# A change to a kernel

A Trainium2 kernel in Tile for eight cores. Each change is traced through the code before it is run; then its result is given, and at the end why.

## The reference

~~~python
import numpy as np
import jax
import jax.numpy as jnp
def _softmax(x, axis=-1):
    return jax.nn.softmax(x, axis=axis)
def _gelu(x):
    return jax.nn.gelu(x, approximate=True)
def _silu(x):
    return jax.nn.silu(x)
def _sigmoid(x):
    return jax.nn.sigmoid(x)
def _layernorm(x, axis=-1, eps=1e-05):
    m = jnp.mean(x, axis=axis, keepdims=True)
    v = jnp.var(x, axis=axis, keepdims=True)
    return (x - m) / jnp.sqrt(v + eps)
def _scatter_add(tgt, idx, src, axis=0):
    return tgt.at[idx].add(src)
def _segment_sum(src, seg, n):
    return jax.ops.segment_sum(src, seg, n)
kernel_name = 'mk_xattn_ffn_d1_seqx_r4_b64dce'
def setup_float32(seed: int=0):
    np.random.seed(seed)
    _w = jnp.asarray
    def _rec_inputs():
        import jax
        import jax.numpy as jnp
        _rk = jax.random.key(0)
        x = -0.0002928 + 1 * jax.random.normal(jax.random.fold_in(_rk, 1), (8, 512, 256), jnp.float32)
        _lenS = 512 - jax.random.randint(jax.random.fold_in(_rk, 7), (8,), 0, max(1, 512 // 4) + 1, jnp.int32)
        _lenS2 = 512 - jax.random.randint(jax.random.fold_in(_rk, 8), (8,), 0, max(1, 512 // 4) + 1, jnp.int32)
        _ctx_1024P = jax.random.normal(jax.random.fold_in(_rk, 11), (8, 16, 256), jnp.float32)
        _ctx_1024c = jax.random.dirichlet(jax.random.fold_in(_rk, 511), 0.3 * jnp.ones((16,), jnp.float32), (8, 512))
        _ctx_1024t = jnp.einsum('bsk,bkd->bsd', _ctx_1024c, _ctx_1024P)
        _ctx_1024t = _ctx_1024t * jax.lax.rsqrt(jnp.mean(jnp.square(_ctx_1024t)) + 1e-12) * 0.953939
        ctx_1024 = -1.39393e-06 + 0.999914 * (_ctx_1024t + 0.3 * jax.random.normal(jax.random.fold_in(_rk, 611), (8, 512, 256), jnp.float32))
        return (x, ctx_1024)
    x, ctx_1024 = _rec_inputs()
    def _L0_xattn_setup():
        import jax, jax.numpy as jnp
        import numpy as np
        import math
        NUM_HEADS = 16
        SIZE = 256
        HEAD_SIZE = SIZE // NUM_HEADS
        B, S = (2, 512)
        def _split_heads(x):
            b, s, _ = x.shape
            return x.reshape(b, s, NUM_HEADS, HEAD_SIZE).transpose(0, 2, 1, 3)
        key = jax.random.key(0)
        ks = jax.random.split(key, 11)
        sc = 1.0 / math.sqrt(SIZE)
        inp = {'q': jax.random.normal(ks[0], (B, S, SIZE), dtype=jnp.float32), 'k': jax.random.normal(ks[1], (B, S, SIZE), dtype=jnp.float32), 'v': jax.random.normal(ks[2], (B, S, SIZE), dtype=jnp.float32), 'Wq': jax.random.normal(ks[3], (SIZE, SIZE), dtype=jnp.float32) * sc, 'bq': jax.random.normal(ks[4], (SIZE,), dtype=jnp.float32) * sc, 'Wk': jax.random.normal(ks[5], (SIZE, SIZE), dtype=jnp.float32) * sc, 'bk': jax.random.normal(ks[6], (SIZE,), dtype=jnp.float32) * sc, 'Wv': jax.random.normal(ks[7], (SIZE, SIZE), dtype=jnp.float32) * sc, 'bv': jax.random.normal(ks[8], (SIZE,), dtype=jnp.float32) * sc, 'Wo': jax.random.normal(ks[9], (SIZE, SIZE), dtype=jnp.float32) * sc, 'bo': jax.random.normal(ks[10], (SIZE,), dtype=jnp.float32) * sc}
        return inp
    _L0_xattn_all = _L0_xattn_setup()
    _L0_xattn_in = {k: v for k, v in _L0_xattn_all.items() if k in ('Wq', 'bq', 'Wk', 'bk', 'Wv', 'bv', 'Wo', 'bo')}
    del _L0_xattn_all
    def _L0_ffn_setup():
        import jax, jax.numpy as jnp
        import numpy as np
        NUM_GEMMS = 8
        HIDDEN = 256
        INTER = 1024
        key = jax.random.key(0)
        k_x, k_w1, k_b1, k_w2, k_b2 = jax.random.split(key, 5)
        x = jax.random.normal(k_x, (8, 512, HIDDEN), dtype=jnp.float32)
        s1 = 1.0 / np.sqrt(HIDDEN)
        s2 = 1.0 / np.sqrt(INTER)
        W1 = jax.random.uniform(k_w1, (NUM_GEMMS, INTER, HIDDEN), jnp.float32, -s1, s1)
        b1 = jax.random.uniform(k_b1, (NUM_GEMMS, INTER), jnp.float32, -s1, s1)
        W2 = jax.random.uniform(k_w2, (NUM_GEMMS, HIDDEN, INTER), jnp.float32, -s2, s2)
        b2 = jax.random.uniform(k_b2, (NUM_GEMMS, HIDDEN), jnp.float32, -s2, s2)
        return {'x': x, 'W1': W1, 'b1': b1, 'W2': W2, 'b2': b2}
    _L0_ffn_all = _L0_ffn_setup()
    _L0_ffn_in = {k: v for k, v in _L0_ffn_all.items() if k in ('W1', 'b1', 'W2', 'b2')}
    del _L0_ffn_all
    return {'x': x, 'ctx_1024': ctx_1024, 'L0_xattn_Wq': _L0_xattn_in['Wq'], 'L0_xattn_bq': _L0_xattn_in['bq'], 'L0_xattn_Wk': _L0_xattn_in['Wk'], 'L0_xattn_bk': _L0_xattn_in['bk'], 'L0_xattn_Wv': _L0_xattn_in['Wv'], 'L0_xattn_bv': _L0_xattn_in['bv'], 'L0_xattn_Wo': _L0_xattn_in['Wo'], 'L0_xattn_bo': _L0_xattn_in['bo'], 'L0_ffn_W1': _L0_ffn_in['W1'], 'L0_ffn_b1': _L0_ffn_in['b1'], 'L0_ffn_W2': _L0_ffn_in['W2'], 'L0_ffn_b2': _L0_ffn_in['b2']}
def reference_float32(x, ctx_1024, L0_xattn_Wq, L0_xattn_bq, L0_xattn_Wk, L0_xattn_bk, L0_xattn_Wv, L0_xattn_bv, L0_xattn_Wo, L0_xattn_bo, L0_ffn_W1, L0_ffn_b1, L0_ffn_W2, L0_ffn_b2):
    import jax
    import jax.numpy as jnp
    def _L0_xattn_ref(q, k, v, Wq, bq, Wk, bk, Wv, bv, Wo, bo):
        import jax, jax.numpy as jnp
        import numpy as np
        import math
        NUM_HEADS = 16
        SIZE = 256
        HEAD_SIZE = SIZE // NUM_HEADS
        B, S = (2, 512)
        def _split_heads(x):
            b, s, _ = x.shape
            return x.reshape(b, s, NUM_HEADS, HEAD_SIZE).transpose(0, 2, 1, 3)
        qh = _split_heads(q @ Wq.T + bq) / math.sqrt(HEAD_SIZE)
        kh = _split_heads(k @ Wk.T + bk)
        vh = _split_heads(v @ Wv.T + bv)
        scores = jnp.einsum('bhqd,bhkd->bhqk', qh, kh)
        attn = jax.nn.softmax(scores, axis=-1)
        ctx = jnp.einsum('bhqk,bhkd->bhqd', attn, vh)
        ctx = ctx.transpose(0, 2, 1, 3).reshape(q.shape[0], -1, SIZE)
        return ctx @ Wo.T + bo
    def _L0_ffn_ref(x, W1, b1, W2, b2):
        import jax, jax.numpy as jnp
        import numpy as np
        NUM_GEMMS = 8
        HIDDEN = 256
        INTER = 1024
        orig_shape = x.shape
        token_num = int(np.prod(orig_shape[:-1]))
        m = token_num // NUM_GEMMS
        xg = x.reshape(NUM_GEMMS, m, HIDDEN)
        h1 = jnp.einsum('gmh,goh->gmo', xg, W1) + b1[:, None, :]
        h2 = jnp.einsum('gmo,gho->gmh', h1, W2) + b2[:, None, :]
        return h2.reshape(orig_shape)
    x = x + _L0_xattn_ref(_layernorm(x, axis=-1), ctx_1024, ctx_1024, L0_xattn_Wq, L0_xattn_bq, L0_xattn_Wk, L0_xattn_bk, L0_xattn_Wv, L0_xattn_bv, L0_xattn_Wo, L0_xattn_bo)
    x = x + _L0_ffn_ref(_layernorm(x, axis=-1), L0_ffn_W1, L0_ffn_b1, L0_ffn_W2, L0_ffn_b2)
    return x
_drawn_inputs = setup_float32
def setup_float32(seed=0):
    import zlib
    import numpy as np
    out = dict(_drawn_inputs(seed))
    spreads = {}
    factors = {'L0_xattn_bq': 4.595, 'L0_xattn_bk': 8.0, 'L0_ffn_b1': 3.302, 'L0_ffn_b2': 3.791}
    for name, (base, spread) in spreads.items():
        noise = np.random.default_rng([zlib.crc32(name.encode()), seed]).standard_normal(out[name].shape)
        drawn = base * np.exp(spread * noise) if base else spread * noise
        out[name] = jnp.asarray(drawn.astype(out[name].dtype))
    for name, factor in factors.items():
        out[name] = (out[name] * factor).astype(out[name].dtype)
    return out
def setup_inputs():
    return {k: jnp.asarray(v).astype(jnp.bfloat16) for k, v in setup_float32(0).items()}
def reference(**inputs):
    out = reference_float32(**{k: v.astype(jnp.float32) for k, v in inputs.items()})
    return jax.tree.map(lambda v: v.astype(jnp.bfloat16), out)
~~~

## The kernel

This version passes the check below.

~~~python
from concourse import bass, mybir
from concourse.replica_groups import get_cc_xor_peer_info
BF = mybir.dt.bfloat16
F32 = mybir.dt.float32
I32 = mybir.dt.int32
ACTF = mybir.ActivationFunctionType
ALU = mybir.AluOpType
AX = mybir.AxisListType
ET = mybir.EngineType
PE, ACT, DVE, POOL, SP = ET.PE, ET.Activation, ET.DVE, ET.Pool, ET.SP
NH, HD, S, D, DI = 16, 16, 512, 256, 1024
KT = 4
NC = 4
LN_EPS = 1e-5
HP = HD + 1
SAFE_SQ = -1.0
IF_SLOT = 13
RING = 48
def input_shard_spec():
    cores = ("core_a", "core_b", "hbm")
    return {
        "x": (cores, None, None),
        "ctx_1024": (cores, None, None),
        "L0_ffn_W1": (cores, None, None),
        "L0_ffn_b1": (cores, None),
        "L0_ffn_W2": (cores, None, None),
        "L0_ffn_b2": (cores, None),
    }
def kernel(tc, ins, outs):
    nc = tc.nc
    out = outs[0]
    x_d, ctx_d = ins["x"], ins["ctx_1024"]
    wq_d, wk_d, wv_d, wo_d = (ins["L0_xattn_W" + k] for k in "qkvo")
    bq_d, bk_d, bv_d, bo_d = (ins["L0_xattn_b" + k] for k in "qkvo")
    w1_d, b1_d, w2_d, b2_d = (ins["L0_ffn_" + k] for k in ("W1", "b1", "W2", "b2"))
    with (
        tc.sbuf_pool(name="sb", bufs=1) as sb,
        tc.sbuf_pool(name="wk", bufs=2) as wk,
        tc.psum_pool(name="ps", bufs=1) as ps,
    ):
        T = lambda shape, name, dt=BF: sb.tile(shape, dt, name=name)
        recv = [T([128, 7, D], f"recv{c}") for c in range(NC)]
        osb = [T([128, D], f"osb{c}") for c in range(NC)]
        bank = lambda n, k, name: ps.tile([128, n, 512], F32, name=name, offset=2048 * k)
        P = [ps.tile([128, 512], F32, name=f"p{k}", offset=2048 * k) for k in range(6)]
        pv = ps.tile([128, 512], F32, name="pv", offset=2048 * 6)
        m0 = ps.tile([128, 512], F32, name="m0", offset=2048 * 7)
        sc = [bank(3, 0, "sc0"), bank(3, 3, "sc1")]
        spare = NH * HP
        pvx = pv[:, spare:512]
        def bf(t):
            return t.bitcast(BF)
        ctxn, xn_nat = T([128, KT, D], "ctxn"), T([128, NC, D], "xn_nat")
        wqn, wkn, wvn, won = (T([128, 2, D], f"w{k}n") for k in "qkvo")
        w1n, w2n = T([128, 8, D], "w1n"), T([128, 2, DI], "w2n")
        brow = T([12, 128], "brow")
        b1r, bvr, bor = T([128, DI], "b1r"), T([128, D], "bvr"), T([128, D], "bor")
        ident, zer, blk = T([128, 128], "ident"), T([128, 512], "zer"), T([128, 4], "blk")
        wkT, wqT = T([128, 2, NH, 32], "wkT"), T([128, 2, NH, 32], "wqT")
        v_aug = T([128, KT, NH, HP], "v_aug")
        nhalf = T([128, NC], "nhalf", F32)
        ctxT, kT, qT = T([128, 2, S], "ctxT"), T([128, 4, S], "kT"), T([128, NC, 4, 128], "qT")
        bcol = T([128, 12], "bcol", F32)
        mv1, ve1, rs1 = T([128, NC, 2], "mv1", F32), T([128, NC], "ve1", F32), T([128, NC], "rs1", F32)
        xln, xT, xbT = T([128, NC, D], "xln"), T([128, NC, 2, 128], "xT"), T([128, NC, 2, 128], "xbT")
        wvT, w2T, weff = T([128, 2, D], "wvT"), T([128, 8, D], "w2T"), T([128, 2, D], "weff")
        cen = T([128, 256], "cen")
        wg = T([128, 2, 512], "wg")
        ri = T([128, 2, 512], "ri")
        beffb, beff = T([128, 2, 128], "beffb"), T([128, D], "beff", F32)
        xb = T([128, NC - 1, D], "xb", F32)
        ksq, qsq = T([128, 4, S], "ksq"), T([128, 4, S], "qsq")
        exu = T([128, RING, 512], "exu")
        cn = [T([128, NH, HD], f"cn{c}") for c in range(NC)]
        cT = [T([128, 2, 128], f"cT{c}") for c in range(NC)]
        flag, nm = T([1, 1], "flag", I32), T([128, 2], "nm")
        xv = x_d[0].rearrange("(p t) d -> p t d", t=NC)
        w3 = lambda w: w[:, :].rearrange("(o p) d -> p o d", p=128)
        row = lambda b: b.rearrange("(a d) -> a d", a=1)
        browp = brow[:].rearrange("r (j e) -> r j e", e=32)
        nc.sync.dma_start(out=xn_nat[:, 0, :], in_=xv[:, 0, :])
        nc.scalar.dma_start(out=wkn[:], in_=w3(wk_d))
        nc.sync.dma_start(out=ctxn[:], in_=ctx_d[0].rearrange("(p t) d -> p t d", t=KT))
        nc.vector.memset(zer[:], 0.0)
        nc.vector.memset(brow[:], 0.0)
        nc.gpsimd.memset(ident[:], 0.0)
        nc.gpsimd.affine_select(
            out=ident[:], in_=ident[:], compare_op=ALU.not_equal, fill=1.0, base=0,
            pattern=[[-1, 128]], channel_multiplier=1,
        )
        nc.vector.memset(browp[0:4, :, HD : HD + 1], 1.0)
        nc.sync.dma_start(out=wqn[:], in_=w3(wq_d))
        nc.scalar.dma_start(out=browp[0:4, :, 0:HD], in_=bk_d[:].rearrange("(g j d) -> g j d", j=4, d=HD))
        nc.sync.dma_start(out=browp[4:8, :, 0:HD], in_=bq_d[:].rearrange("(g j d) -> g j d", j=4, d=HD))
        for w in (wkT, wqT):
            for kb in range(2):
                nc.vector.memset(w[:, kb, :, :], 0.0)
        nc.gpsimd.memset(nhalf[:], -0.5)
        nc.sync.dma_start(out=xn_nat[:, 1:NC, :], in_=xv[:, 1:NC, :])
        nc.sync.dma_start(out=wvn[:], in_=w3(wv_d))
        nc.sync.dma_start(out=bvr[:], in_=row(bv_d[:]).to_broadcast([128, D]))
        nc.sync.dma_start(out=w2n[:], in_=w2_d[0].rearrange("(o p) d -> p o d", p=128))
        nc.sync.dma_start(out=brow[8:10, :], in_=bo_d[:].rearrange("(k p) -> k p", p=128))
        nc.sync.dma_start(out=brow[10:12, :], in_=b2_d[0].rearrange("(k p) -> k p", p=128))
        nc.sync.dma_start(out=w1n[:], in_=w1_d[0].rearrange("(k p) d -> p k d", p=128))
        nc.sync.dma_start(out=won[:], in_=w3(wo_d))
        nc.sync.dma_start(out=bor[:], in_=row(bo_d[:]).to_broadcast([128, D]))
        nc.sync.dma_start(out=b1r[:], in_=b1_d[0:1, :].to_broadcast([128, DI]))
        def tr(dst, src):
            p = src.shape[0]
            nc.tensor.transpose(dst, src, ident[0:p, 0:p])
        def warm(n, dst):
            w = dst.shape[-1]
            for _ in range(n):
                nc.tensor.matmul(dst, zer[:, 0:128], zer[:, 0:w], start=True, stop=True)
        def ln1_stats(c):
            st = wk.tile([128, 6], F32, name="st1")
            nc.vector.bn_stats(st[:], xn_nat[:, c, :])
            nc.vector.bn_aggr(mv1[:, c, :], st[:])
        def ln1_rstd(c0, c1):
            nc.vector.tensor_scalar(ve1[:, c0:c1], mv1[:, c0:c1, 1], LN_EPS, None, op0=ALU.add)
            nc.gpsimd.tensor_tensor(rs1[:, c0:c1], ve1[:, c0:c1], nhalf[:, c0:c1], op=ALU.pow)
        def ln1_apply(c):
            nc.vector.tensor_scalar(
                xln[:, c, :], xn_nat[:, c, :], mv1[:, c, 0:1], rs1[:, c : c + 1],
                op0=ALU.subtract, op1=ALU.mult,
            )
        def w_tr(dst, wn, o):
            for kb in range(2):
                tr(dst[:, kb * 128 : (kb + 1) * 128], wn[:, o, kb * 128 : (kb + 1) * 128])
        def w_evac(dst, o, src):
            nc.vector.tensor_copy(
                dst[:, :, 8 * o : 8 * o + 8, 0:HD], src.rearrange("p (k h d) -> p k h d", k=2, d=HD)
            )
        def w_tr4(dst, wn):
            for kb in range(2):
                for o in range(2):
                    tr(dst[:, kb * 256 + o * 128 : kb * 256 + (o + 1) * 128], wn[:, o, kb * 128 : (kb + 1) * 128])
        heads = lambda w, kb, g: w[:, kb, 4 * g : 4 * g + 4, :].rearrange("p h d -> p (h d)")
        def k_project(g, b, act=False):
            for kb in range(2):
                nc.tensor.matmul(b, heads(wkT, kb, g), ctxT[:, kb, :], start=kb == 0, stop=kb == 1)
            if act:
                nc.scalar.activation(kT[:, g, :], b, ACTF.Identity, bias=bcol[:, g : g + 1])
            else:
                nc.vector.tensor_scalar(kT[:, g, :], b, bcol[:, g : g + 1], None, op0=ALU.add)
        def q_mms(c, g, b):
            for kb in range(2):
                nc.tensor.matmul(
                    b[:, g * 128 : (g + 1) * 128], heads(wqT, kb, g), xT[:, c, kb, :], start=kb == 0, stop=kb == 1
                )
        def q_evac(c, g0, g1, b):
            nc.vector.tensor_tensor(
                qT[:, c, g0:g1, :], b[:, g0 * 128 : g1 * 128].rearrange("p (g t) -> p g t", t=128),
                bcol[:, 4 + g0 : 4 + g1].unsqueeze(2).to_broadcast([128, g1 - g0, 128]), op=ALU.add,
            )
        groups = [list(range(u, min(u + 3, NC * NH))) for u in range(0, NC * NH, 3)]
        NG = len(groups)
        def scores(i):
            for kt in range(KT):
                for s, u in enumerate(groups[i]):
                    c, h = divmod(u, NH)
                    g, j = divmod(h, 4)
                    r = slice(32 * j, 32 * j + HP)
                    nc.tensor.matmul(
                        sc[i % 2][:, s, kt * 128 : (kt + 1) * 128],
                        kT[r, g, kt * 128 : (kt + 1) * 128], qT[r, c, g, :],
                        start=True, stop=True,
                    )
        def expo(i):
            n, u = len(groups[i]), groups[i][0] % RING
            nc.scalar.activation(exu[:, u : u + n, :], sc[i % 2][:, 0:n, :], ACTF.Exp, scale=0.25)
        def pv_unit(u):
            h = u % NH
            for kt in range(KT):
                nc.tensor.matmul(
                    pv[:, h * HP : (h + 1) * HP], exu[:, u % RING, kt * 128 : (kt + 1) * 128],
                    v_aug[:, kt, h, :], start=kt == 0, stop=kt == KT - 1,
                )
        def norm(c, h0, h1, src=None, dst=None):
            n = h1 - h0
            src = pv[:, h0 * HP : h1 * HP] if src is None else src
            dst = cn[c][:, h0:h1, :] if dst is None else dst
            v = src.rearrange("p (h d) -> p h d", d=HP)
            rc = wk.tile([128, NH], F32, name="rc")
            nc.vector.reciprocal(rc[:, 0:n], v[:, :, HD])
            nc.vector.tensor_tensor(
                dst, v[:, :, 0:HD], rc[:, 0:n].unsqueeze(2).to_broadcast([128, n, HD]), op=ALU.mult
            )
        man = tc.manual_schedule(engines={PE, ACT, DVE, POOL})
        man.__enter__()
        warm(6, P[3][:])
        ln1_stats(0)
        ln1_rstd(0, 1)
        ct = [bf(P[0][:])[:, 0:512], bf(P[1][:])[:, 0:512]]
        for kb in range(2):
            for t in range(KT):
                tr(ct[kb][:, t * 128 : (t + 1) * 128], ctxn[:, t, kb * 128 : (kb + 1) * 128])
            nc.scalar.copy(ctxT[:, kb, :], ct[kb])
        ln1_apply(0)
        p2, p4 = bf(P[2][:]), bf(P[4][:])
        w_tr(p2[:, 0:256], wkn, 0)
        w_evac(wkT, 0, p2[:, 0:256])
        x_ps = bf(m0[:])
        for kb in range(2):
            tr(x_ps[:, kb * 128 : (kb + 1) * 128], xln[:, 0, kb * 128 : (kb + 1) * 128])
        nc.vector.tensor_copy(xT[:, 0, :, :], x_ps[:, 0:256].rearrange("p (k t) -> p k t", k=2))
        wq_ps = bf(pv[:])
        w_tr(wq_ps[:, 0:256], wqn, 0)
        w_evac(wqT, 0, wq_ps[:, 0:256])
        tr(p2[:, 0:8], brow[0:8, :])
        nc.scalar.copy(bcol[:, 0:8], p2[:, 0:8])
        for half, b in ((0, P[4]), (1, P[5])):
            for kb in range(2):
                nc.tensor.matmul(
                    b[:, 0:256], heads(wkT, kb, 0), ctxT[:, kb, half * 256 : (half + 1) * 256],
                    start=kb == 0, stop=kb == 1,
                )
        q_mms(0, 0, m0[:])
        for half, b in ((0, P[4]), (1, P[5])):
            nc.scalar.activation(
                kT[:, 0, half * 256 : (half + 1) * 256], b[:, 0:256], ACTF.Identity, bias=bcol[:, 0:1]
            )
        q_evac(0, 0, 1, m0[:])
        k_project(1, P[3][:], act=True)
        q_mms(0, 1, pv[:])
        q_evac(0, 1, 2, pv[:])
        w_tr(p4[:, 0:256], wkn, 1)
        w_tr(p4[:, 256:512], wqn, 1)
        w_evac(wkT, 1, p4[:, 0:256])
        w_evac(wqT, 1, p4[:, 256:512])
        outv = out[:, :, :].rearrange("b (p t) d -> t p b d", t=NC)
        def gather(cc, c):
            for arm in tc.SwitchCoreId([POOL, SP]):
                rank = arm.logical % 8
                if rank == 0:
                    total = 0
                    for r in range(1, 8):
                        base = (arm.logical % 128) + r
                        total += get_cc_xor_peer_info(base, r, node_id_4=arm.node_id_4).peer_dma_mask.bit_count()
                    nc.sync.dma_start(out=outv[c, :, 0, :], in_=osb[c][:])
                    if c == 0:
                        cc.wait_entry_barrier(synchronizes=[r[:] for r in recv])
                    cc.wait_inc(cc.sems[c], total, acquire=[recv[c][:]])
                    nc.sync.dma_start(out=outv[c, :, 1:8, :], in_=recv[c][:])
                else:
                    peer = get_cc_xor_peer_info(arm.logical % 128, rank, node_id_4=arm.node_id_4)
                    cc.remote_dma(
                        recv[c][:, rank - 1, :], osb[c][:], remote_sem=cc.sems[c],
                        pid=peer.peer_pid, routing_id=peer.peer_routing_id,
                        dma_engine_mask=peer.peer_dma_mask,
                    )
        def j_fill(n, dst):
            return lambda: warm(n, dst)
        def j_stats(c):
            return lambda: ln1_stats(c)
        def j_rstd(c0, c1):
            return lambda: ln1_rstd(c0, c1)
        def j_k(g, b):
            return lambda: k_project(g, b[:])
        def j_q0(b):
            def f():
                q_mms(0, 2, b[:])
                q_mms(0, 3, b[:])
                q_evac(0, 2, 4, b[:])
            return f
        def j_apply(c0, c1):
            def f():
                for c in range(c0, c1):
                    ln1_apply(c)
            return f
        def j_xt(c0, c1, b):
            def f():
                p = bf(b[:])
                for c in range(c0, c1):
                    for kb in range(2):
                        k = (c - c0) * 2 + kb
                        tr(p[:, k * 128 : (k + 1) * 128], xln[:, c, kb * 128 : (kb + 1) * 128])
                nc.vector.tensor_copy(
                    xT[:, c0:c1, :, :],
                    p[:, 0 : (c1 - c0) * 256].rearrange("p (c k t) -> p c k t", c=c1 - c0, k=2),
                )
            return f
        def j_q(c, b):
            def f():
                for g in range(4):
                    q_mms(c, g, b[:])
                q_evac(c, 0, 4, b[:])
            return f
        def j_wv(b):
            def f():
                p = bf(b[:])
                w_tr4(p, wvn)
                nc.vector.tensor_copy(wvT[:], p[:, 0:512].rearrange("p (k d) -> p k d", k=2))
            return f
        def j_v(half, b):
            def f():
                for t2 in range(2):
                    t = half * 2 + t2
                    for kb in range(2):
                        nc.tensor.matmul(
                            b[:, t2 * 256 : (t2 + 1) * 256], ctxT[:, kb, t * 128 : (t + 1) * 128], wvT[:, kb, :],
                            start=kb == 0, stop=kb == 1,
                        )
                nc.vector.tensor_tensor(
                    v_aug[:, half * 2 : half * 2 + 2, :, 0:HD],
                    b[:].rearrange("p (t h d) -> p t h d", t=2, d=HD),
                    bvr[:].rearrange("p (h d) -> p h d", d=HD).unsqueeze(1).to_broadcast([128, 2, NH, HD]),
                    op=ALU.add,
                )
            return f
        def j_w2(kh, b):
            def f():
                p = bf(b[:])
                for k in range(4):
                    for o in range(2):
                        kk = kh * 4 + k
                        tr(p[:, k * 256 + o * 128 : k * 256 + (o + 1) * 128], w2n[:, o, kk * 128 : (kk + 1) * 128])
                for k2 in range(2):
                    nc.vector.tensor_copy(
                        w2T[:, kh * 4 + 2 * k2 : kh * 4 + 2 * k2 + 2, :],
                        p[:, k2 * 512 : (k2 + 1) * 512].rearrange("p (k d) -> p k d", k=2),
                    )
            return f
        def j_weff(ib, kh, b):
            def f():
                for k in range(4 * kh, 4 * kh + 4):
                    nc.tensor.matmul(
                        b[:, ib * 256 : (ib + 1) * 256], w1n[:, k, ib * 128 : (ib + 1) * 128],
                        w2T[:, k, :], start=k == 0, stop=k == 7,
                    )
                if ib == 1 and kh == 1:
                    nc.vector.tensor_copy(weff[:], b[:].rearrange("p (k d) -> p k d", k=2))
            return f
        def j_wc(b):
            def f():
                for ib in range(2):
                    for kb in range(2):
                        z = 128 * (kb != ib)
                        nc.tensor.matmul(
                            b[:, ib * 256 : (ib + 1) * 256], cen[:, z : z + 128], weff[:, kb, :],
                            start=kb == 0, stop=kb == 1,
                        )
                nc.vector.tensor_copy(ri[:, :, 256:512], b[:].rearrange("p (k d) -> p k d", k=2))
            return f
        def j_wo(b):
            def f():
                p = bf(b[:])
                w_tr4(p, won)
                nc.vector.tensor_copy(wg[:, :, 0:256], p[:, 0:512].rearrange("p (k d) -> p k d", k=2))
            return f
        def j_g(b):
            def f():
                for ib in range(2):
                    for mk in range(2):
                        nc.tensor.matmul(
                            b[:, ib * 256 : (ib + 1) * 256], won[:, mk, ib * 128 : (ib + 1) * 128],
                            ri[:, mk, 256:512], start=mk == 0, stop=mk == 1,
                        )
                nc.vector.tensor_copy(wg[:, :, 256:512], b[:].rearrange("p (k d) -> p k d", k=2))
            return f
        def j_bc():
            p = bf(pvx)[:, 0:12]
            tr(p, brow[:])
            nc.vector.tensor_copy(bcol[:, 8:12], p[:, 8:12])
        def j_xb():
            nc.gpsimd.tensor_tensor(
                xb[:], xn_nat[:, 0 : NC - 1, :], bor[:].unsqueeze(1).to_broadcast([128, NC - 1, D]), op=ALU.add
            )
        bcs = T([128, 2], "bcs", F32)
        def j_bias(o):
            def f():
                junk = wk.tile([128, DI], BF, name="junk")
                nc.vector.tensor_tensor_reduce(
                    junk[:], w2n[:, o, :], b1r[:], 1.0, 0.0, ALU.mult, ALU.add, bcs[:, o : o + 1]
                )
            return f
        def j_bias2():
            nc.gpsimd.tensor_tensor(bcs[:], bcs[:], bcol[:, 10:12], op=ALU.add)
            nc.gpsimd.tensor_copy(beffb[:], bcs[:].unsqueeze(2).to_broadcast([128, 2, 128]))
        def j_beff():
            for o in range(2):
                b = pvx[:, 0:128]
                nc.tensor.matmul(b, beffb[:, o, :], ident[:], start=True, stop=True)
                nc.vector.tensor_copy(beff[:, o * 128 : (o + 1) * 128], b)
        def j_xbt(b):
            def f():
                p = bf(b[:])
                for kb in range(2):
                    for c in range(NC):
                        k = kb * NC + c
                        tr(p[:, k * 128 : (k + 1) * 128], xn_nat[:, c, kb * 128 : (kb + 1) * 128])
                for kb in range(2):
                    nc.vector.tensor_scalar(
                        xbT[:, :, kb, :], p[:, kb * 512 : (kb + 1) * 512].rearrange("p (c t) -> p c t", c=NC),
                        bcol[:, 8 + kb : 9 + kb], None, op0=ALU.add,
                    )
            return f
        def j_ksq(g0, g1):
            return lambda: nc.gpsimd.tensor_tensor(ksq[:, g0:g1], kT[:, g0:g1], kT[:, g0:g1], op=ALU.mult)
        def j_qsq(c0, c1):
            def f():
                q = qT[:, c0:c1].rearrange("p c g t -> p c (g t)")
                nc.gpsimd.tensor_tensor(qsq[:, c0:c1, :], q, q, op=ALU.mult)
            return f
        def j_n1(a, src):
            def f():
                for g in range(4):
                    for t in range(4):
                        k = a * 64 + (g * 4 + t) * 4
                        nc.tensor.matmul(
                            pvx[:, k : k + 4], src[:, g, t * 128 : (t + 1) * 128], blk[:], start=True, stop=True
                        )
                nc.vector.tensor_reduce(nm[:, a : a + 1], pvx[:, a * 64 : a * 64 + 64], axis=AX.X, op=ALU.max)
            return f
        def j_n2():
            p = bf(pvx)
            for a in range(2):
                tr(p[0:1, a * 128 : (a + 1) * 128], nm[:, a : a + 1])
            n2 = wk.tile([1, 2], F32, name="n2")
            nc.vector.tensor_reduce(
                n2[:], p[0:1, 0:256].rearrange("p (a n) -> p a n", a=2), axis=AX.X, op=ALU.max
            )
            nc.vector.tensor_scalar(
                flag[:], n2[:, 0:1], n2[:, 1:2], SAFE_SQ, op0=ALU.mult, op1=ALU.is_gt
            )
        def t_tr(c, kb, b):
            tr(b[:, kb * 128 : (kb + 1) * 128], cn[c][:, 8 * kb : 8 * kb + 8, :].rearrange("p h d -> p (h d)"))
        def j_t1(c, b):
            def f():
                for kb in range(2):
                    t_tr(c, kb, bf(b[:]))
                nc.vector.tensor_copy(cT[c][:], bf(b[:])[:, 0:256].rearrange("p (k t) -> p k t", k=2))
            return f
        def t_rstd(x2):
            st = wk.tile([128, 6], F32, name="st2")
            mv = wk.tile([128, 2], F32, name="mv2")
            rs = wk.tile([128, 1], F32, name="rs2")
            ve = wk.tile([128, 1], F32, name="ve2")
            nc.vector.bn_stats(st[:], x2)
            nc.vector.bn_aggr(mv[:], st[:])
            nc.vector.tensor_scalar(ve[:], mv[:, 1:2], LN_EPS, None, op0=ALU.add)
            nc.gpsimd.tensor_tensor(rs[:], ve[:], nhalf[:, 0:1], op=ALU.pow)
            return rs
        def t_last(c, b, rs, x2b):
            nc.vector.scalar_tensor_tensor(
                osb[c][:], b[:, 256:512], rs[:, 0:1], x2b[:], op0=ALU.mult, op1=ALU.add
            )
        pend = {}
        def j_t2(c, b):
            def f():
                for kb in range(2):
                    nc.tensor.matmul(b[:], cT[c][:, kb, :], wg[:, kb, :], start=kb == 0, stop=False)
                for kb in range(2):
                    nc.tensor.matmul(
                        b[:, 256:512], xbT[:, c, kb, :], ri[:, kb, 256:512], start=False, stop=kb == 1
                    )
                x2 = wk.tile([128, D], F32, name="x2")
                x2b = wk.tile([128, D], F32, name="x2b")
                nc.vector.tensor_tensor(x2[:], b[:, 0:256], xb[:, c, :], op=ALU.add)
                nc.gpsimd.tensor_tensor(x2b[:], x2[:], beff[:], op=ALU.add)
                pend[c] = (b, t_rstd(x2[:]), x2b)
            return f
        def j_t3(c, cc):
            def f():
                t_last(c, *pend[c])
                gather(cc, c)
            return f
        def row_max_shift():
            nmx = wk.tile([128, NH], F32, name="nmx")
            neg, qs = T([128, NH, 32], "neg"), T([128, 4, 128], "qs")
            nc.vector.memset(neg[:], 0.0)
            with tc.For_i(0, NC, 1) as c:
                qc = qT[:, bass.ds(c, 1), :, :].rearrange("p c g t -> p (c g) t")
                nc.vector.tensor_copy(qs[:], qc)
                for h in range(NH):
                    g, j = divmod(h, 4)
                    r = slice(32 * j, 32 * j + HD)
                    b = sc[1][:, h % 3, :]
                    nc.tensor.matmul(b, qs[r, g, :], kT[r, g, :], start=True, stop=True)
                    nc.vector.tensor_reduce(nmx[:, h : h + 1], b, axis=AX.X, op=ALU.max)
                nc.vector.tensor_scalar(neg[:, :, HD], nmx[:], -1.0, None, op0=ALU.mult)
                p = bf(sc[0][:, 0, :])
                for g in range(4):
                    tr(p[:, g * 128 : (g + 1) * 128], neg[:, 4 * g : 4 * g + 4, :].rearrange("p h d -> p (h d)"))
                nc.vector.tensor_tensor(qc, qs[:], p[:, 0:512].rearrange("p (g t) -> p g t", g=4), op=ALU.add)
        def redo(i):
            exv = exu[:].rearrange("p (c g j) (k q) -> p c g j k q", c=3, g=4, k=KT)
            ks, qs3 = T([128, S], "ks"), T([128, 3, 128], "qs3")
            vs, es = T([128, KT, 4, HP], "vs"), T([128, 2, 4, KT, 128], "es")
            vg = v_aug[:].rearrange("p t (g j) d -> p t g j d", j=4)
            with tc.For_i(0, 4, 1) as g:
                nc.vector.tensor_copy(ks[:], kT[:, bass.ds(g, 1), :].rearrange("p a s -> p (a s)"))
                nc.vector.tensor_copy(qs3[:], qT[:, 0:3, bass.ds(g, 1), :].rearrange("p c a t -> p c (a t)"))
                nc.vector.tensor_copy(vs[:], vg[:, :, bass.ds(g, 1), :, :].rearrange("p t a j d -> p t (a j) d"))
                for j in range(4):
                    r = slice(32 * j, 32 * j + HP)
                    for kp in range(2):
                        k = slice(2 * kp, 2 * kp + 2)
                        for k2 in range(2):
                            kt = 2 * kp + k2
                            nc.tensor.matmul(
                                sc[kp][:, k2, 0:384], ks[r, kt * 128 : (kt + 1) * 128], qs3[r, :, :],
                                start=True, stop=True,
                            )
                        src = sc[kp][:, 0:2, 0:384].rearrange("p k (c q) -> p k c q", c=3)
                        for c in range(3):
                            dst = es[:, c, j, k, :] if c < 2 else exv[:, c, bass.ds(g, 1), j, k, :].rearrange(
                                "p a k q -> p (a k) q"
                            )
                            nc.scalar.activation(dst, src[:, :, c, :], ACTF.Exp, scale=0.25)
                for c in range(2):
                    z = 4 * c * HP
                    for j in range(4):
                        for kt in range(KT):
                            nc.tensor.matmul(
                                m0[:, z + j * HP : z + (j + 1) * HP], es[:, c, j, kt, :], vs[:, kt, j, :],
                                start=kt == 0, stop=kt == KT - 1,
                            )
                for c in range(2):
                    cg = cn[c][:].rearrange("p (g j) d -> p g j d", j=4)
                    z = 4 * c * HP
                    norm(c, 0, 4, m0[:, z : z + 4 * HP], cg[:, bass.ds(g, 1), :, :].rearrange("p a j d -> p (a j) d"))
            scores(i + 1)
        with tc.collective(
            replica_groups=[list(range(8))], shared_outs=[r[:] for r in recv], sems=NC
        ) as cc:
            nc.vector.memset(v_aug[:, :, :, HD], 1.0)
            nc.gpsimd.memset(blk[:], 0.0)
            for j in range(4):
                nc.gpsimd.memset(blk[32 * j : 32 * j + HD, j : j + 1], 1.0)
            nc.gpsimd.memset(ri[:, :, 0:256], 0.0)
            for kb in range(2):
                nc.gpsimd.tensor_copy(ri[:, kb, kb * 128 : (kb + 1) * 128], ident[:])
            nc.gpsimd.memset(cen[:], -1.0 / D)
            nc.gpsimd.tensor_tensor(cen[:, 0:128], cen[:, 0:128], ident[:], op=ALU.add)
            jobs = {
                -1: [j_stats(1), j_rstd(1, 2)],
                0: [j_k(2, m0), j_q0(pv), j_apply(1, 2), j_fill(2, m0[:]), j_xt(1, 2, m0), j_ksq(0, 2)],
                1: [j_k(3, pv), j_q(1, m0), j_wv(pv), j_ksq(2, 4)],
                2: [j_v(0, m0), j_fill(2, pv[:]), j_stats(2), j_stats(3), j_rstd(2, 4)],
                3: [j_v(1, pv), j_fill(1, m0[:]), j_w2(0, m0), j_qsq(0, 2)],
                4: [j_apply(2, 4), j_w2(1, m0), j_fill(1, pv[:]), j_xt(2, 4, pv)],
                5: [j_q(2, m0)],
                6: [j_q(3, m0), j_qsq(2, 4), j_xb],
                7: [j_weff(0, 0, m0)],
                8: [j_weff(0, 1, m0), j_bias(0)],
                9: [j_weff(1, 0, m0), j_bias(1)],
                10: [j_weff(1, 1, m0), j_bias2],
                11: [j_wc(m0)],
                12: [j_wo(m0)],
                13: [j_g(m0)],
                14: [j_xbt(m0)],
                15: [j_t1(0, m0)],
                16: [j_t2(0, m0)],
                17: [j_t3(0, cc), j_t1(1, m0)],
                18: [j_t2(1, m0)],
                19: [j_t3(1, cc), j_t1(2, m0)],
                20: [j_t2(2, m0)],
            }
            late = {6: [j_bc], 7: [j_n1(0, ksq)], 9: [j_n1(1, qsq)], 10: [j_n2], 14: [j_beff]}
            fills = {5: 1, 6: 1, 12: 2, 15: 3, 17: 3, 19: 3}
            first = 5
            done = {"u": 0}
            def pv_step(limit, most):
                n = 0
                while done["u"] < limit and n < most:
                    u = done["u"]
                    pv_unit(u)
                    n += 1
                    done["u"] += 1
                    if u % NH == NH - 1 and u < NC * NH - 1:
                        norm(u // NH, 0, NH)
                        break
                return n
            def upto(i):
                u = groups[i][0] if i < NG else NC * NH
                return min(u, 2 * NH) if i < IF_SLOT else u
            halfway = []
            scores(0)
            for job in jobs[-1]:
                job()
            for i in range(NG - 1):
                expo(i)
                scores(i + 1)
                if i == IF_SLOT - 1:
                    v = nc.values_load(flag[0:1, 0:1], engines=[PE, ACT, DVE, POOL, SP], min_val=0, max_val=1)
                if i == IF_SLOT:
                    assert done["u"] == 2 * NH and groups[i][-1] < 3 * NH
                    with tc.If(v > 0):
                        row_max_shift()
                        redo(i)
                for job in jobs.get(i, ()):
                    job()
                if i >= first:
                    warm(fills.get(i, 0), pvx)
                    pv_step(upto(i), 4)
                for job in late.get(i, ()):
                    job()
                if done["u"] >= 3 * NH + 8 and not halfway:
                    halfway.append(i)
                    norm(NC - 1, 0, 8)
            L = NC - 1
            expo(NG - 1)
            lasth = upto(NG - 1) % NH
            while done["u"] < upto(NG - 1):
                pv_step(upto(NG - 1), 100)
            f0, f1 = sc[NG % 2][:, 0, :], sc[NG % 2][:, 1, :]
            for kb in range(2):
                nc.tensor.matmul(f1, xbT[:, L, kb, :], ri[:, kb, :], start=kb == 0, stop=False)
            t_tr(L, 0, bf(f0))
            nc.vector.tensor_copy(cT[L][:, 0, :], bf(f0)[:, 0:128])
            nc.tensor.matmul(f1, cT[L][:, 0, :], wg[:, 0, :], start=False, stop=False)
            norm(L, 8, lasth)
            pv_step(NC * NH, 100)
            norm(L, lasth, NH)
            t_tr(L, 1, bf(f0))
            nc.vector.tensor_copy(cT[L][:, 1, :], bf(f0)[:, 128:256])
            nc.tensor.matmul(f1, cT[L][:, 1, :], wg[:, 1, :], start=False, stop=True)
            j_t3(2, cc)()
            rs = t_rstd(f1[:, 0:256])
            x2b = wk.tile([128, D], F32, name="x2b")
            nc.vector.tensor_tensor(x2b[:], f1[:, 0:256], beff[:], op=ALU.add)
            t_last(L, f1, rs, x2b)
            gather(cc, L)
        man.__exit__(None, None, None)
~~~

## The check

Each version is built for the chip and then run in the instruction-level simulator with its race detector on. The run must end, and the outputs must be finite and agree with the reference within bounds. A version can fail by a data race, a semaphore race, a deadlock, NaN or inf, wrong values, a read of memory that it has not written, or a refusal by the build. The simulator fills memory that was never written with NaN and refuses most reads of bytes that still belong to an earlier tile. Tile gives a tile its slot at its first write; tiles of one tag take their slots in the order in which the code first writes them, while other ready work may be reordered; a deadlock over slots is found when the kernel is built. The race detector takes semaphore waits and drains, with what follows from them, as order. Queue order serves between TensorE's matmuls and transposes, except in the row-tile case below; on another engine it does not order a compute instruction's write after an earlier compute instruction's read, whatever the distance. It also counts as data races, when nothing orders them, two engines on one PSUM bank and 32-partition quadrant, reads included; two matmuls from different row tiles of one tiling mode into one bank and quadrant; and two Pool instructions in which different Q7 cores both read or both write the same 16 partitions, the cores being counted from each operand's start partition. A wait on an engine's compute instruction covers its earlier compute instructions. Most reads of SBUF or PSUM bytes last written under another tensor's name are refused, padding included.

## Change 1, to the kernel above

~~~diff
--- before.py
+++ after.py
@@ -88,6 +88,7 @@
             out=ident[:], in_=ident[:], compare_op=ALU.not_equal, fill=1.0, base=0,
             pattern=[[-1, 128]], channel_multiplier=1,
         )
+        nc.vector.memset(browp[0:8, :, HD : HD + 1], 400.0)
         nc.vector.memset(browp[0:4, :, HD : HD + 1], 1.0)
         nc.sync.dma_start(out=wqn[:], in_=w3(wq_d))
         nc.scalar.dma_start(out=browp[0:4, :, 0:HD], in_=bk_d[:].rearrange("(g j d) -> g j d", j=4, d=HD))
@@ -169,7 +170,7 @@
                     )
         def expo(i):
             n, u = len(groups[i]), groups[i][0] % RING
-            nc.scalar.activation(exu[:, u : u + n, :], sc[i % 2][:, 0:n, :], ACTF.Exp, scale=0.25)
+            nc.scalar.activation(exu[:, u : u + n, :], sc[i % 2][:, 0:n, :], ACTF.Exp, scale=0.25 if i > IF_SLOT else 0.0)
         def pv_unit(u):
             h = u % NH
             for kt in range(KT):
@@ -475,7 +476,7 @@
                 nc.vector.tensor_copy(qs[:], qc)
                 for h in range(NH):
                     g, j = divmod(h, 4)
-                    r = slice(32 * j, 32 * j + HD)
+                    r = slice(32 * j, 32 * j + HP)
                     b = sc[1][:, h % 3, :]
                     nc.tensor.matmul(b, qs[r, g, :], kT[r, g, :], start=True, stop=True)
                     nc.vector.tensor_reduce(nmx[:, h : h + 1], b, axis=AX.X, op=ALU.max)
~~~

### Trace

1. Hunk 1 adds a Vector memset of 400.0 over `browp[0:8, :, HD : HD + 1]`, an [8, 4, 1] slice of `brow`, before the memset of rows 0:4 to 1.0. Hunk 2 gives `expo(i)` scale 0.0 for i <= 13 and 0.25 above, writing `exu` from `sc[i % 2]`. Hunk 3 widens the contraction in `row_max_shift` from 16 to 17 partitions of `qs` and `kT`, output in `sc[1]`, banks 3 to 5.

2. Values in `brow`. The zero fill comes first, then rows 0:8 at column 16 of each block of 32 become 400, then rows 0:4 become 1.0. Rows 0-3 (bk) end at 1.0 and rows 4-7 (bq) at 400. Are these writes ordered? All three are traced on `brow` outside the manual schedule and overlap, so the framework records each write after write. The bias DMAs fill columns 0:HD only and come later in the trace. Partition start 0, an SBUF target and bf16 are legal for Vector. 400 is 1.5625 * 256, exact in bf16.

3. Where the 400 travels. `tr(p2[:, 0:8], brow[0:8, :])` and `nc.scalar.copy(bcol[:, 0:8], ...)` put 400 in `bcol[32j+16, 4:8]`. Column 16 of each head in `wqT` is zero, since `w_evac` fills only `0:HD`, so `q_evac` yields qT = 400 on those rows. kT there is 1.0. Each raw score becomes q.k + 400, the same shift for every key of a query.

4. Does exp overflow? At scale 0.25 the shift alone gives exp(100), about 2.7e43, above the fp32 limit. Groups 0 to 13 now use scale 0.0: a finite score times 0 is 0, so `exu` holds 1.0. The PV denominators are 512, and `norm` writes finite values. No inf arises there.

5. The ones must not survive. `flag` is n2[0]*n2[1] > SAFE_SQ, with SAFE_SQ = -1.0. The inputs are maxima of sums of squares, so the product is >= 0 and the flag is 1. `qsq` holds about 160000 on rows 32j+16, finite in bf16, and `blk` is 0 there, so it contributes 0. `with tc.If(v > 0)` is always taken.

6. Which results does the branch replace? At i = 13, expo(13) covers units 39-41 and scores(14) is in `sc[0]`. `done["u"] == 2 * NH` is asserted, so only units 0-31 went through PV. `redo` rebuilds es for c = 0, 1 and rewrites all of `cn[0]`, `cn[1]` over g = 0..3, j = 0..3. For c = 2 it writes `exv` index 32 + 4g + j, units 32-47, covering ones in 32-41. It then ends with `scores(i + 1)`, remaking group 14 from shifted qT. expo(14) has 14 > 13, scale 0.25, units 42-44; expo(15) writes 45-47; unit 48 goes to ring slot 0, already consumed. Does anything read `cn` earlier? `j_t1(0, m0)` is at slot 15, after the branch. Every placeholder is replaced.

7. Is the shift removed for all later scores? `r` now includes row 32j+16, so nmx = m + 400, with m the largest q.k. `neg[:, :, HD]` is -(m + 400) in bf16, spacing 2 below 512 and 4 above. The transpose lands on row 32j+16, and `qs + p` gives 400 - round(m + 400), i.e. -m within 1 or 2. After 0.25 the exponent's largest value is at most about 0.5. The residual multiplies kT = 1.0 for every key, so it cancels in numerator and denominator. With the old 16-row slice the maximum would lack 400 while q keeps it; the third hunk closes that. The loop over c = 0..3 covers every chunk, including chunk 3.

8. Do the 17 rows create new hazards? Rows 32j..32j+16 stay inside one 32-row tile, the slice `scores` uses. Both operands are fully written: qs by `tensor_copy(qs[:], qc)`, kT by the projections. For h = 0, 1, 2, 3 the banks are 3, 4, 5, 3; the matmul of h = 3 must wait for the reduce of h = 0, which waited on its matmul, so row tiles 0 and 3 do not meet in bank 3. The output footprint is unchanged.

9. Is ACTIVATE with scale 0.0 legal? The Trainium skill (ScalarE: Activation LUTs) describes func(scale * in + bias) with an immediate scale; zero is an ordinary fp32 value. The read and write footprints of `expo` stay the same, so waits stay the same. Every group read is fully written by `scores`.

10. No fault remains. The riskiest new access is the 17th row in the maximum together with the 400; it is closed by `r = slice(32 * j, 32 * j + HP)` and the unconditional rebuild through `redo(i)`. The leftover error is a per-query constant of at most 0.5 in the exponent, which normalisation removes. The forecast is a pass.

Verdict before the run: it passes the check (chance of passing: 92 in 100).

### Result

The version passed the check.

## Why change 1 passed

A near version produced NaN or inf:

~~~text
concourse.bass_interp.WorkerFailure: Worker process crashed during simulation: 1 (exit code 1), 2 (exit code 1), 3 (exit code 1), 4 (exit code 1), 5 (exit code 1), 6 (exit code 1), 7 (exit code 1), 8 (exit code 1)
Worker 1 raised bass_rust.NonfiniteError: dt.float32@sc0_119_set:[[1536, 128], [1, 1536]]_acted has 196608 nonfinite elements, 100%
(The other workers' errors are in this exception's `raised`, and on stderr.)
~~~

From that version to this one:

~~~diff
--- before.py
+++ after.py
@@ -171,5 +171,5 @@
         def expo(i):
             n, u = len(groups[i]), groups[i][0] % RING
-            nc.scalar.activation(exu[:, u : u + n, :], sc[i % 2][:, 0:n, :], ACTF.Exp, scale=0.25)
+            nc.scalar.activation(exu[:, u : u + n, :], sc[i % 2][:, 0:n, :], ACTF.Exp, scale=0.25 if i > IF_SLOT else 0.0)
         def pv_unit(u):
             h = u % NH
~~~

The added `nc.vector.memset(browp[0:8, :, HD : HD + 1], 400.0)` leaves 400 in the four bq rows, so each early raw score is q.k + 400. Before the shift, the easiest break is `expo`: at 0.25 the offset alone asks for exp(100), about 2.7e43, beyond fp32.

The near version differs only in `scale=0.25`. Its message names `sc0` and 196608 nonfinite elements, 128 * 1536, a whole three-bank group; likely this is `expo(0)`. With `scale=0.25 if i > IF_SLOT else 0.0`, groups 0 to 13 give exp(0) = 1.

These ones are placeholders. `SAFE_SQ = -1.0` makes the flag true, and `redo(i)` rebuilds `cn[0]` and `cn[1]`, units 32 to 47 of `exu`, and group 14's scores before `j_t1(0, m0)` in slot 15.

The 400 then leaves through `r = slice(32 * j, 32 * j + HP)`: row 16 of each head enters the maximum, so the subtraction removes the offset as well. The bf16 rounding residue is the same for every key of a query and cancels in `norm`. The deciding rule comes from the code, namely softmax's invariance to a per-query constant plus the fp32 range, and the message confirms the range. No run on a chip is shown.

The trace in hindsight. The forecast was right. Steps 4, 6 and 7 decided it: no overflow, every placeholder replaced, the offset inside the maximum.

Step 2 says "The bias DMAs fill columns 0:HD only". That holds for bk and bq; the loads of `bo_d` and `b2_d` fill all 128 columns, but of rows 8 to 11, outside the memset's rows 0 to 7, so the conclusion stands.

The recounted numbers hold: 14 groups cover units 0 to 41, `redo` covers 32 to 47, banks 3, 4, 5, 3 for heads 0 to 3.

The pass settles the open doubts for the simulator: scale 0.0 in ACTIVATE, the order of the overlapping memsets and the 17-row contraction. The old 16-row maximum beside the 400 was not run.

To carry over. When a change adds a large constant to softmax scores, check every exponential taken before the maximum is subtracted, that the maximum includes the constant, and that each placeholder result is rebuilt before its first lasting use.
